# A change to a kernel

A Trainium2 kernel in raw Bass. Each change is traced through the code before it is run; then its result is given, and at the end why.

## The inputs

From the reference program:

~~~python
kernel_name = 'mk_prb_d1_jaxref_r4_3f738c'
~~~

The reference program's inputs, by name, type and shape:

~~~text
L0_attn_hidden_states: float32 [2, 1024, 1024]
L0_attn_q_weight: float32 [1024, 1024]
L0_attn_q_scale: float32 [1024]
L0_attn_k_weight: float32 [256, 1024]
L0_attn_k_scale: float32 [256]
L0_attn_v_weight: float32 [256, 1024]
L0_attn_v_scale: float32 [256]
L0_attn_o_weight: float32 [1024, 1024]
L0_attn_o_scale: float32 [1024]
L0_ffn_gate_w: int32 [1024, 3584]
L0_ffn_gate_z: int32 [8, 3584]
L0_ffn_gate_s: float32 [8, 3584]
L0_ffn_up_w: int32 [1024, 3584]
L0_ffn_up_z: int32 [8, 3584]
L0_ffn_up_s: float32 [8, 3584]
L0_ffn_down_w: int32 [3584, 1024]
L0_ffn_down_z: int32 [28, 1024]
L0_ffn_down_s: float32 [28, 1024]
~~~

## The kernel

This version passes the check below. Parts that the changes do not touch are left out, as marked.

~~~python
import concourse.bass as bass
from concourse import mybir
from contextlib import ExitStack
P = 128
T, H = 2048, 1024
S = 1024
KT = H // P
I = 3584
IT = I // P
PAIRS = IT // 2
D = 32
FQ, FK = 8, 2
# ... lines 13 to 16 left out
XS = 256.0
QB = 4096.0
MU = 16384.0
UNITS, STEPS = 32, 512
LEAD = 25
TILES = 3 * IT
HALVES = 2
RING = 4
FLOOR = 2.0 ** -60
RMAX = bass.bass_isa.ReduceOp.max
def round_of(u, kt):
    return 8 * u + kt
def duo_of(u, j, hp):
    return 8 * u + 2 * j + hp
EARLY_ROWS = [(2, 10, 0), (2, 11, 0)] + [(3, p, h) for p in range(9) for h in range(2)] + [(3, p, 0) for p in range(9, 12)]
EARLY = len(EARLY_ROWS)
def early_row(c, p, h):
# ... lines 34 to 39 stand in the diff
TURNS = (1, 2)
# ... lines 41 to 59 left out
    def inc(self, ins):
        self.n += 1
        return ins.then_inc(self.sem, 1)
    def value(self):
        return self.base + self.n
    def enter(self, start, i, per):
        self.base, self.n = start + i * per, 0
    def leave(self, total):
        self.base, self.n = 0, total
def layer_kernel(nc, x, wq, sq, wk, sk, wv, sv, wo, so, gw, gz, gs, uw, uz, us, dw, dz, ds, out, zscr, wscr, yscr, kscr, vscr, rscr):
    f32, f16, i32 = mybir.dt.float32, mybir.dt.float16, mybir.dt.int32
    ALU = mybir.AluOpType
    ACT = mybir.ActivationFunctionType
    AX = mybir.AxisListType.X
    add, sub, mult, amin, amax, iseq = ALU.add, ALU.subtract, ALU.mult, ALU.min, ALU.max, ALU.is_equal
    ctx = ExitStack()
    with ctx:
# ... lines 77 to 83 left out
        zone_b = zone[:, 64 * 256:139 * 256]
        def view(zone, kb, words, dt=f32):
            v = zone[:, kb * 256:kb * 256 + words]
            return v if dt == f32 else v.bitcast(dt)
# ... lines 88 to 103 left out
        mask = view(zone_b, 68, 512)
        def output(p):
            return rv2[:, p, :] if p < 2 else outs[:, p % 3, :]
        qz = view(zone_a, 0, 16384, f16).rearrange("p (g h c) -> p g h c", g=16, h=2)
# ... lines 108 to 110 left out
        kst = view(zone_b, 16, 1024, f16).rearrange("p (n c) -> p n c", n=2)
        prob = view(zone_b, 24, 8192).rearrange("p (n c) -> p n c", n=8)
        num = view(zone_b, 56, 1024).rearrange("p (n c) -> p n c", n=2)
        den = view(zone_b, 60, 1024).rearrange("p (n c) -> p n c", n=2)
        vst = view(zone_b, 68, 512).rearrange("p (n k d) -> p n k d", n=2, k=8)
        duo = [view(zone_b, kb, 1024) for kb in (64, 70, 8)]
        zone_d = zone_b[:, 74 * 256:75 * 256]
        mxs = zone_d[:, 0:64].rearrange("p (n h c) -> p n h c", n=2, h=2)
# ... lines 119 to 133 stand in the diff
        def x_half(hf):
# ... lines 135 to 141 left out
        id32 = sb("id32", [P, P])
        id16 = sb("id16", [P, P], f16)
# ... lines 144 to 146 left out
        tab = zone_c[:, 0:IT * 16].rearrange("p (t m g) -> p t m g", t=IT, m=2)
        dtab = zone_c[:, IT * 16:IT * 24].rearrange("p (t o) -> p t o", t=IT)
        cmx = zone_c[:, IT * 24:IT * 26].rearrange("p (t m) -> p t m", t=IT)
# ... lines 150 to 152 left out
        ssum, spar, cc = cols(0, 20), cols(20, 20), cols(40, 20)
# ... lines 154 to 156 left out
        cm, cmr, fac, gam = cols(140, 3), cols(143, 3), cols(146, 3), cols(149, 1)
# ... lines 158 to 167 stand in the diff
        def turn_bank(i):
# ... lines 169 to 189 stand in the diff
            def load_x(c):
# ... lines 191 to 240 left out
            def compact_sums(u):
                sp.wait_ge(s["evd_ok"], u + 1)
                for h in range(4):
                    sp.dma_start(dcp[32 * h:32 * h + 32, u % 2, :],
                                 den[32 * h:32 * h + 1, u % 2, :].rearrange("a (j i) -> a j i", i=16)
                                 ).then_inc(s[f"dc_in{u % 2}"], 16)
            def store_inverse(u):
                sp.wait_ge(s["rc_ok"], u + 1)
                sp.dma_start(rscr[u, :].rearrange("(p i) -> p i", i=16), dcp[:, u % 2, :]).then_inc(s["rs_out"], 16)
            def spread_inverse(u):
                sp.wait_ge(s["rs_out"], 16 * (u + 1))
                for h in range(4):
                    sp.dma_start(den[32 * h:32 * h + 32, u % 2, :], rscr[u, 512 * h:512 * h + 512].partition_broadcast(32)
                                 ).then_inc(s[f"rb_in{u % 2}"], 16)
# ... lines 255 to 266 left out
            sp.wait_ge(s["h2_ok"], 40)
# ... lines 268 to 273 stand in the diff
                    sp.wait_ge(s[f"weights{n % 4}"], 16 * (n // 4))
                sp.dma_start(wscr[t, m, :, :], zscr[t, m, :].partition_broadcast(P)).then_inc(s[f"preset{n % 4}"], 16)
            sp.wait_ge(s["z_out"], 16)
            for e in range(STEPS):
                u, k = e // 16, e % 16
                if e % 6 == 0 and e // 6 < TILES:
                    preset_weights(e // 6)
                if u % 2 == 0 and k == 2 and u + 2 < UNITS:
                    if u:
                        sp.wait_ge(s["pv_pe"], round_of(u, 0))
                    load_v(u // 2 + 1)
                if k == 7 and u:
                    compact_sums(u - 1)
                if k == 8 and u + 1 < UNITS:
                    load_m(u + 1)
                if k == 11 and u:
# ... lines 290 to 315 stand in the diff
                    src = wscr[j, 0:2, :, :].rearrange("m p c -> p m c")
                    dst = ring[:, buf, :].rearrange("p (m c) -> p m c", m=2)
                else:
                    oh, q = (j - IT) // (IT // 4), (j - IT) % (IT // 4)
                    src = wscr[4 * q:4 * q + 4, 2, :, 512 * oh:512 * oh + 512].rearrange("t p c -> p t c")
                    dst = ring[:, buf, :].rearrange("p (t c) -> p t c", t=4)
# ... lines 322 to 333 stand in the diff
            def rows_of(of, hf, n):
# ... lines 335 to 337 left out
                sp.dma_start(rows(hf, n), rows_of(x, hf, n)).then_inc(s[f"xr_in{n % 2}"], 16)
# ... lines 339 to 359 stand in the diff
                load_block(k)
            for oh in range(2):
                load_sums(0, oh)
            for k in range(dn_block(0, 0, 0) + RING, gu_block(1, 0) + RING):
                load_block(k)
# ... lines 365 to 387 left out
        def _(pool):
# ... lines 389 to 400 left out
            def add_pair(u, j, hp):
                n, e = duo_of(u, j, hp), 16 * u + 4 * j + hp
                pool.wait_ge(s["exp_ok"], 2 * (e + 3))
                if n == 2:
                    pool.wait_ge(s["kv_out"], 64)
                if n >= 3:
                    pool.wait_ge(s["dn_pe"], (n - 3) // 2 + 1)
                nc.gpsimd.tensor_tensor(duo[n % 3], prob[:, prob_slot(e), :], prob[:, prob_slot(e + 2), :], add).then_inc(s["sum_ok"], 1)
# ... lines 409 to 411 left out
            def tail_of(u):
                pool.wait_ge(s["oh_ok"], u + 1)
                c0 = 512 * (u % 2)
                nc.gpsimd.tensor_tensor(qz[:, u // 2, 1, c0:c0 + 512], num[:, u % 2, :], qz[:, u // 2, 0, c0:c0 + 512], sub
                                        ).then_inc(s["ol_ok"], 1)
            def add_weights(n):
                t, m = n // 3, n % 3
                pool.wait_ge(s[f"preset{n % 4}"], 16 * (n // 4 + 1))
                if m < 2:
                    src = (gw, uw)[m].rearrange("(g p) i -> p g i", p=P)[:, :, t * P:(t + 1) * P]
                    dst = wscr[t, m, :, :].rearrange("p (g c) -> p g c", g=KT)
# ... lines 423 to 432 stand in the diff
                    if u >= 2 and j == 0:
# ... lines 434 to 448 stand in the diff
                nc.gpsimd.tensor_copy(hT[:, t, 0, :], sil[:, t % 2, :]).then_inc(s["hi_ok"], 1)
                pool.wait_ge(s["hi_ok"], n + 1)
                nc.gpsimd.tensor_tensor(hT[:, t, 1, :], sil[:, t % 2, :], hT[:, t, 0, :], sub).then_inc(s["lo_ok"], 1)
            def add_attention(hf, oh, s2):
# ... lines 453 to 455 left out
                nc.gpsimd.tensor_tensor(to, to, sil[:, s2, :], add).then_inc(s["add_ok"], 1)
# ... lines 457 to 465 left out
        def _(act):
            A = nc.scalar.activation
# ... lines 468 to 547 left out
            for c in range(NC):
                i = 4 * (c + 1)
                for p in range(12):
# ... lines 551 to 560 left out
                    if c + 1 < NC:
# ... lines 562 to 579 left out
                        elif p == 10:
                            evac_low(i + 3)
                head(c, 11)
            def exp_step(e):
                if e == 6:
                    act.wait_ge(s["kv_out"], 64)
# ... lines 586 to 592 stand in the diff
                      scale=gam[:, 0:1]).then_inc(s["exp_ok"], 1)
            def evacuate_values(u):
                act.wait_ge(s["pv_pe"], round_of(u, 7) + 1)
                if u >= 2:
                    act.wait_ge(s["ol_ok"], u - 1)
                A(num[:, u % 2, :], ps[:, 6, :], ACT.Copy).then_inc(s["ev_ok"], 1)
            def evacuate_sums(u):
                act.wait_ge(s["dn_pe"], 4 * u + 4)
                if u >= 2:
                    act.wait_ge(s["mu_ok"], u - 1)
                A(den[:, u % 2, :], ps[:, 7, :], ACT.Copy).then_inc(s["evd_ok"], 1)
            def head_of(u):
# ... lines 605 to 610 stand in the diff
                u, k = e // 16, e % 16
                if e + 1 < STEPS:
# ... lines 613 to 615 left out
                if k == 5 and u:
# ... lines 617 to 646 stand in the diff
                act.wait_ge(s["first_pe"], v + 1)
                if g < KT - 1:
                    A(pair, pair, ACT.Copy, scale=tab[:, t, 0, g:g + 1]).then_inc(s["act_ok"], 1)
                else:
# ... lines 651 to 654 left out
                    A(sil[:, s2, :].rearrange("p (a c) -> p a c", a=2), pair, ACT.Silu,
                      scale=tab[:, t, 0, g:g + 1]).then_inc(s["act_ok"], 1)
# ... lines 657 to 678 left out
        def _(dve):
            V = nc.vector
            ch = Tally(s["chain"])
            def settle():
                dve.wait_ge(s["chain"], ch.value())
# ... lines 684 to 751 left out
            def channel_scales(a, b):
                ch.inc(V.tensor_scalar(cc[:, a:b], ssum[:, a:b], 1.0 / H, 1e-8, mult, amax))
                settle()
                ch.inc(V.tensor_tensor(cc[:, a:b], cc[:, a:b], spar[:, a:b], mult))
                settle()
                ch.inc(V.tensor_scalar(cc[:, a:b], cc[:, a:b], FMAX, -FMAX, amin, amax))
                settle()
# ... lines 759 to 777 left out
            def guard(y, r, f):
                ch.inc(V.tensor_scalar(r, y, 1e6, -1e6, amin, amax))
                ch.inc(V.tensor_scalar(f, y, 0.0, 0.0, mult, iseq))
                settle()
                dve.nop(nofuse=True)
                return V.copy_predicated(r, f, y)
# ... lines 784 to 805 left out
                    V.tensor_reduce(mxs[:, u % 2, half, i % 16:i % 16 + 1], ps[:, (2 * i + half) % 3, :], AX, amax).then_inc(s["max_ok"], 1)
            def top_max(u):
                dve.wait_ge(s["max_ok"], 32 * u + 32)
                V.tensor_reduce(mtop, mxs[:, u % 2, :, :].rearrange("p h c -> p c h"), AX, amax).then_inc(s["top_ok"], 1)
# ... lines 810 to 814 left out
                V.scalar_tensor_tensor(mrow[:, u % 2, 1, :], m, -1.0 / MU, mrow[:, u % 2, 0, :], mult, sub).then_inc(s["mrow_ok"], 1)
            def invert(u):
                dve.wait_ge(s[f"dc_in{u % 2}"], 64 * (u // 2 + 1))
                V.reciprocal(dcp[:, u % 2, :], dcp[:, u % 2, :]).then_inc(s["rc_ok"], 1)
            for c in range(NC):
                i = 4 * (c + 1)
                for p in range(12):
# ... lines 822 to 841 left out
                    guard_output(c, p)
# ... lines 843 to 848 stand in the diff
                u, k = e // 16, e % 16
                if e + LEAD < STEPS:
                    row_max(e + LEAD)
                if k == 6 and u + 1 < UNITS:
# ... lines 853 to 948 stand in the diff
                dve.wait_ge(s["second_pe"], v + 1)
                if g < KT - 1:
                    V.tensor_scalar(pair, pair, tab[:, t, 1, g:g + 1], None, mult).then_inc(s["dve_ok"], 1)
                else:
                    dve.wait_ge(s["act_ok"], v + 1)
                    h = sil[:, s2, :].rearrange("p (a c) -> p a c", a=2)
                    V.scalar_tensor_tensor(h, pair, tab[:, t, 1, g:g + 1], h, mult, mult).then_inc(s["dve_ok"], 1)
            def dve_down(hf, oh, it, s2):
# ... lines 957 to 959 left out
                if it < IT - 1:
                    V.tensor_scalar(pair, pair, dtab[:, it, o:o + 1], None, mult).then_inc(s["dve_ok"], 1)
# ... lines 962 to 988 left out
        def _(pe):
# ... lines 990 to 1048 left out
            def turn_values(c):
                for fv in range(2):
                    pe.wait_ge(s["r_ok"], 12 * c + fv + 1)
                    pe.wait_ge(s["xh_out" if fv == 0 else "xl_out"], 4 * (c + 1))
                    for t in range(4):
                        last = TR(ps[:, 6 + fv, t * P:(t + 1) * P], rv2[:, fv, t * P:(t + 1) * P], id32[:])
                    last.then_inc(s["v_pe"], 1)
            def key_scores(m):
                e, a = m // 2, m % 2
                u, kt, hp = e // 16, e % 16 // 2, e % 2
                if m % 32 == 0:
                    pe.wait_ge(s[f"m_in{u % 3}"], 32 * (u // 3 + 1))
                if m >= 3:
                    pe.wait_ge(s["exp_ok"], m - 2)
                MM(ps[:, 3 + m % 3, :], kst[0:98, u // 2 % 2, kt * P:(kt + 1) * P],
                   qst[u % 3][0:98, 2 * hp + a, :], start=True, stop=True).then_inc(s["st_pe"], 1)
            def values(u, kt):
                pe.wait_ge(s["exp_ok"], 2 * (16 * u + 2 * kt + 2))
                if kt == 0:
                    if u % 2 == 0:
                        pe.wait_ge(s[f"v_in{u // 2 % 2}"], 16 * (u // 4 + 1))
                    if u:
                        pe.wait_ge(s["ev_ok"], u)
                for h in range(4):
                    last = MM(ps[32 * h:32 * h + 32, 6, :], vst[:, u // 2 % 2, kt, :],
                              prob[:, prob_slot(2 * kt + h // 2), h % 2 * 512:(h % 2 + 1) * 512], start=(kt == 0), stop=(kt == 7))
# ... lines 1075 to 1081 stand in the diff
                        pe.wait_ge(s["evd_ok"], u)
                for h in range(4):
# ... lines 1084 to 1089 stand in the diff
            turn_high(1)
# ... lines 1091 to 1127 left out
            for e in range(STEPS):
# ... lines 1129 to 1135 left out
                if 2 * e + 4 < 2 * STEPS:
# ... lines 1137 to 1139 left out
                elif e % 4 == 0 and e >= 4:
                    t = e - 4
                    values(t // 16, t % 16 // 2 + 1)
                    if e >= 8:
# ... lines 1144 to 1183 stand in the diff
                    pe.wait_ge(s[f"wr_in{buf}"], 16 * (gu_block(hf, t) // RING + 1))
# ... lines 1185 to 1190 stand in the diff
                                      xT[:, hf, part, g, c * 512:(c + 1) * 512],
                                      start=(g == 0 and part == 0), stop=(part == 1), skip_group_check=(g > 0))
                    last.then_inc(s[done], 1)
            def pe_down(hf, oh, it, s2):
# ... lines 1195 to 1199 left out
                for m, freed, done in ((0, "act_ok", "first_pe"), (1, "dve_ok", "second_pe")):
                    pe.wait_ge(s[freed], v - 1)
                    o = 2 * s2 + m
                    for c in range(2):
                        for part in range(2):
                            last = MM(ps[:, 4 * s2 + 2 * m + c, :],
# ... lines 1206 to 1208 left out
                    last.then_inc(s[done], 1)
            def pe_turn(hf, n, s2, visits):
# ... lines 1211 to 1216 left out
                for b in range(4):
                    c0 = (4 * th + b) * P
# ... lines 1219 to 1225 stand in the diff
                        n = 2 * TURNS.index(j)
                        for th in range(2):
                            pe_turn(0, n + th, th, gu_visit(1, 2 * j + th, 0) - 1)
                    for g in range(KT):
                        for s2 in range(2):
                            if hf == 1 and j in TURNS and g == 0:
                                pe.wait_ge(s["turn_ok"], 4 * (2 * TURNS.index(j) + s2 + 1))
# ... lines 1233 to 1264 left out
~~~

## The check

Each version is built for the chip and then run in the instruction-level simulator with its race detector on. The run must end, and the outputs must be finite and agree with the reference within bounds. A version can fail by a data race, a semaphore race, a deadlock, NaN or inf, wrong values, a read of memory that it has not written, or a refusal by the build. The simulator fills memory that was never written with NaN and refuses most reads of bytes that still belong to an earlier tile.

## Change 1, to the kernel above

~~~diff
--- before.py
+++ after.py
@@ -34,6 +34,12 @@
     return [EARLY_ROWS.index((c, p, h))] if (c, p, h) in EARLY_ROWS else []
 def prob_slot(e):
     return (e + 2) % 8
+def by_vector(u, hp):
+    return u == UNITS - 1 and hp == 1
+OUTPUTS = 2 * 2 * FQ
+WO_GROUPS = ((0, 2), (2, 5), (5, 8))
+def wo_group(k):
+    return [a <= k < b for a, b in WO_GROUPS].index(True)
 GU_VISITS = 8 * IT
 DN_VISITS = 2 * 2 * IT
 HALF_VISITS = GU_VISITS + DN_VISITS
@@ -119,15 +125,16 @@
         mtop = zone_d[:, 64:80]
         ones = zone_d[:, 80:112]
         dcp = zone_d[:, 112:144].rearrange("p (n c) -> p n c", n=2)
-        woT = view(zone_b, 32, 4096, f16).rearrange("p (k c) -> p k c", k=KT)
-        woraw = view(zone_b, 48, 2048).rearrange("p (n c) -> p n c", n=2)
-        wosg = view(zone_b, 64, 1024, f16).rearrange("p (n c) -> p n c", n=2)
-        yo2 = view(zone_b, 64, 1024).rearrange("p (n c) -> p n c", n=2)
-        fino = view(zone_b, 68, 1024, i32).rearrange("p (n c) -> p n c", n=2)
-        ro = view(zone_b, 0, 2048).rearrange("p (n c) -> p n c", n=4)
-        snat_g = view(zone_b, 0, 1024)[0:IT, :].rearrange("t (g c) -> t g c", g=KT)
-        snat_u = view(zone_b, 4, 1024)[0:IT, :].rearrange("t (g c) -> t g c", g=KT)
-        snat_d = view(zone_b, 8, 1024)[0:IT, :]
+        woT = view(zone_b, 20, 4096, f16).rearrange("p (k c) -> p k c", k=FQ)
+        woraw = [view(zone_b, kb, 1024) for kb in (0, 12, 44, 48, 52, 12, 44, 8)]
+        wosg = view(zone_b, 16, 1024, f16).rearrange("p (n c) -> p n c", n=2)
+        yo2 = view(zone_b, 0, 1024).rearrange("p (n c) -> p n c", n=2)
+        fino = view(zone_b, 4, 1024, i32).rearrange("p (n c) -> p n c", n=2)
+        ro = view(zone_b, 36, 2048).rearrange("p (n c) -> p n c", n=4)
+        snat = view(zone_b, 20, 1024)
+        snat_g = snat[0:IT, :].rearrange("t (g c) -> t g c", g=KT)
+        snat_u = snat[32:32 + IT, :].rearrange("t (g c) -> t g c", g=KT)
+        snat_d = snat[64:64 + IT, :]
         hT = view(zone, 0, 28672, f16).rearrange("p (t h c) -> p t h c", t=IT, h=2)
         ring = view(zone, 112, 4096, f16).rearrange("p (n c) -> p n c", n=RING)
         sil = view(zone, 128, 2048).rearrange("p (n c) -> p n c", n=2)
@@ -158,10 +165,10 @@
         pmx, pmx2, pmr = (cols(190 + 28 * j, 28) for j in range(3))
         pmr2 = cols(60, 28)
         inv = view(zone_b, 12, 448).rearrange("p (t m g) -> p t m g", t=IT, m=2)
-        dinv = view(zone_b, 14, 224).rearrange("p (t o) -> p t o", t=IT)
-        few = view(zone_b, 15, 448, i32)
-        flo = view(zone_b, 17, 64)
-        own = view(zone_b, 18, 64)
+        dinv = view(zone_b, 12, 224).rearrange("p (t o) -> p t o", t=IT)
+        few = zone_b[:, 12 * 256 + 448:12 * 256 + 896].bitcast(i32)
+        flo = zone_b[:, 12 * 256 + 896:12 * 256 + 960]
+        own = zone_b[:, 12 * 256 + 960:12 * 256 + 1024]
         ps = ctx.enter_context(nc.psum_tensor("ps", [P, 8, 512], f32))
         def bank16(b):
             return ps[:, b, :].bitcast(f16)
@@ -169,21 +176,30 @@
             return 2 if i in (1, 3) else 6
         def output_bank(n):
             return n % 6 if n < 36 else 3 + n % 3
+        def attention_bank(n):
+            return n % 2 if n < 16 else 6 + n % 2
         names = """x_first0 x_first1 x_first2 x_first3 x_in1 x_in2 x_in3 w_in0 w_in1 w_in2 w_in3 w_in4 w_in5 w_in6 w_in7 par_in snat_in znat_in z_out ident sgn_done abs_done wT_pe wT_out
             stat_ok std_ok norm_ok xc_ok h_ok l_ok xh_pe xl_pe xh_out xl_out snat_pe z_ok pmx_ok pmr_ok
             cm_ok cmr_ok fac_ok chain
             qkv_pe y_ok mask_ok r_ok h2_ok lq_ok v_pe v_out
             kv_out q_in0 q_in1 q_in2 m_in0 m_in1 m_in2 k_in0 k_in1 v_in0 v_in1 const_ok
-            s_pe max_ok top_ok m_pe mrow_ok st_pe exp_ok pv_pe dn_pe sum_ok ev_ok evd_ok
+            s_pe max_ok top_ok m_pe mrow_ok sumv_ok tab_ok st_pe exp_ok pv_pe dn_pe sum_ok ev_ok evd_ok
             dc_in0 dc_in1 rc_ok rs_out rb_in0 rb_in1 mu_ok oh_ok ol_ok
             preset0 preset1 preset2 preset3 weights0 weights1 weights2 weights3 wgu_in0 wgu_in1 wd_in evb_ok
-            wo_in0 wo_in1 wosgn_ok woabs_ok woT_pe woT_out co_ok o_pe yo_ok ro_ok acc_ok
+            wo_in0 wo_in1 wo_in2 wo_in3 wosgn_ok woabs_ok woT_pe woT_out co_ok o_pe yo_ok ro_ok acc_ok
             y_out0 y_out1 y_out2 y_out3 wr_in0 wr_in1 wr_in2 wr_in3
             first_pe second_pe act_ok dve_ok hi_ok lo_ok add_ok y_in0 y_in1 y_in2 y_in3 xr_in0 xr_in1 turn_pe turn_ok out_ok""".split()
         s = {n: sem(n) for n in names}
         WSRC = [(wq, i * P) for i in range(FQ)] + [(wk, i * P) for i in range(FK)] + [(wv, i * P) for i in range(FK)]
         NW = len(WSRC)
         QKV = [10, 11] + list(range(10))
+        def wait_sum(engine, u, j, hp):
+            if by_vector(u, hp):
+                engine.wait_ge(s["sumv_ok"], j + 1)
+            elif u == UNITS - 1:
+                engine.wait_ge(s["sum_ok"], duo_of(u, 0, 0) + j + 1)
+            else:
+                engine.wait_ge(s["sum_ok"], duo_of(u, j, hp) + 1)
         block = ctx.enter_context(nc.Block())
         @block.sync
         def _(sp):
@@ -268,6 +284,16 @@
             sp.wait_ge(s["v_out"], 8)
             load_v(0)
             store_kv(1)
+            def load_tables():
+                sp.wait_ge(s["st_pe"], 32 * (UNITS - 2))
+                sp.dma_start(snat_g, gs.rearrange("g (t c) -> t g c", c=P)).then_inc(s["snat_in"], 16)
+                sp.dma_start(snat_u, us.rearrange("g (t c) -> t g c", c=P)).then_inc(s["snat_in"], 16)
+                sp.dma_start(snat_d, ds).then_inc(s["snat_in"], 16)
+            def load_wo(i):
+                if i >= 4:
+                    sp.wait_ge(s["wosgn_ok"], i - 3)
+                    sp.wait_ge(s["woabs_ok"], i - 3)
+                sp.dma_start(woraw[i], wo[i * P:(i + 1) * P, :]).then_inc(s[f"wo_in{i % 4}"], 16)
             def preset_weights(n):
                 t, m = n // 3, n % 3
                 if n >= 4:
@@ -290,26 +316,19 @@
                     store_inverse(u - 1)
                 if k == 13 and u:
                     spread_inverse(u - 1)
+                if u == UNITS - 2 and k == 1:
+                    load_tables()
+                if u == UNITS - 2 and k == 15:
+                    sp.wait_ge(s["st_pe"], 32 * u + 32)
+                    load_wo(0)
+                if u == UNITS - 1 and k == 3:
+                    sp.wait_ge(s["tab_ok"], 1)
+                    load_wo(1)
                 if k == 14 and u + 3 < UNITS:
                     sp.wait_ge(s["st_pe"], 32 * u + 32)
                     load_q(u + 3)
                     if u % 2 == 1:
                         load_k(u // 2 + 2)
-            compact_sums(UNITS - 1)
-            sp.wait_ge(s["pv_pe"], 8 * UNITS)
-            sp.wait_ge(s["dn_pe"], 4 * UNITS)
-            sp.dma_start(snat_g, gs.rearrange("g (t c) -> t g c", c=P)).then_inc(s["snat_in"], 16)
-            sp.dma_start(snat_u, us.rearrange("g (t c) -> t g c", c=P)).then_inc(s["snat_in"], 16)
-            sp.dma_start(snat_d, ds).then_inc(s["snat_in"], 16)
-            wo_sem = [s["wo_in0"], s["wo_in1"]]
-            for i in range(FQ):
-                if i == 2:
-                    store_inverse(UNITS - 1)
-                    spread_inverse(UNITS - 1)
-                if i >= 2:
-                    sp.wait_ge(s["wosgn_ok"], i - 1)
-                    sp.wait_ge(s["woabs_ok"], i - 1)
-                sp.dma_start(woraw[:, i % 2, :], wo[i * P:(i + 1) * P, :]).then_inc(wo_sem[i % 2], 16)
             def load_block(k):
                 hf, j, buf = k // HALF_BLOCKS, k % HALF_BLOCKS, k % RING
                 if j < IT:
@@ -322,12 +341,10 @@
                 if k >= RING:
                     sp.wait_ge(s["second_pe"], block_visit(k - RING) + 1)
                 sp.dma_start(dst, src).then_inc(s[f"wr_in{buf}"], 16)
-            def store_y(ot, m0, b):
-                for s2 in range(2):
-                    sp.wait_ge(s["acc_ok"], m0 + s2 + 3)
-                    sp.nop(nofuse=True)
-                    sp.dma_start(yscr[bass.ds(ot, 1), :, b * S + s2 * 512:b * S + s2 * 512 + 512].rearrange("a p c -> p (a c)"),
-                                 ro[:, 2 * b + s2, :]).then_inc(s[f"y_out{2 * b + s2}"], 16)
+            def store_y(n):
+                ot, b, s2 = n % 16 // 2, n // 16, n % 2
+                sp.wait_ge(s["acc_ok"], n + 1)
+                sp.dma_start(yscr[ot, :, b * S + s2 * 512:b * S + s2 * 512 + 512], ro[:, n % 4, :]).then_inc(s[f"y_out{n % 4}"], 16)
             def load_sums(hf, oh):
                 src = yscr[4 * oh:4 * oh + 4, :, hf * S:(hf + 1) * S].rearrange("o p c -> p o c")
                 sp.dma_start(sums(hf, oh), src).then_inc(s[f"y_in{2 * hf + oh}"], 16)
@@ -339,21 +356,44 @@
             def store_rows(hf, n):
                 sp.wait_ge(s["turn_ok"], 4 * (4 * hf + n) + 4)
                 sp.dma_start(rows_of(out, hf, n), rows(hf, n)).then_inc(s["out_ok"], 16)
-            for j in range(4):
-                sp.wait_ge(s[f"weights{j}"], 16 * (TILES // 4))
-            sp.wait_ge(s["woT_pe"], FQ)
-            sp.wait_ge(s["woabs_ok"], FQ)
-            load_block(0)
-            load_block(1)
-            for b in range(2):
-                if b == 1:
+            sp.wait_ge(s["pv_pe"], round_of(UNITS - 1, 5) + 1)
+            wait_sum(sp, UNITS - 1, 2, 1)
+            load_wo(2)
+            sp.wait_ge(s["pv_pe"], round_of(UNITS - 1, 6) + 1)
+            wait_sum(sp, UNITS - 1, 3, 0)
+            load_wo(3)
+            wait_sum(sp, UNITS - 1, 3, 1)
+            load_wo(4)
+            sp.wait_ge(s["wosgn_ok"], 2)
+            sp.wait_ge(s["woabs_ok"], 2)
+            load_wo(5)
+            compact_sums(UNITS - 1)
+            for n in range(OUTPUTS):
+                if n == 1:
+                    store_inverse(UNITS - 1)
+                elif n == 2:
+                    spread_inverse(UNITS - 1)
+                elif n == 3:
+                    sp.wait_ge(s["wosgn_ok"], 3)
+                    sp.wait_ge(s["woabs_ok"], 3)
+                    load_wo(6)
+                elif n == 5:
+                    sp.wait_ge(s["dn_pe"], 4 * UNITS)
+                    load_wo(7)
+                elif n == 12:
+                    for j in range(4):
+                        sp.wait_ge(s[f"weights{j}"], 16 * (TILES // 4))
+                    sp.wait_ge(s["wosgn_ok"], 5)
+                    sp.wait_ge(s["woabs_ok"], 5)
+                    load_block(0)
+                    load_block(1)
+                elif n == 18:
                     sp.wait_ge(s["ol_ok"], UNITS)
                     load_block(2)
                     load_block(3)
-                with sp.Fori(0, FQ) as ot:
-                    store_y(ot, ot * 2 + 16 * b, b)
+                store_y(n)
             for j in range(4):
-                sp.wait_ge(s[f"y_out{j}"], 16 * FQ + 16)
+                sp.wait_ge(s[f"y_out{j}"], 16 * (OUTPUTS // 4))
             for k in range(RING, gu_block(0, IT - 1) + 1):
                 load_block(k)
             for k in range(dn_block(0, 0, 0), dn_block(0, 0, 0) + RING):
@@ -423,10 +463,16 @@
                 else:
                     src, dst = dw[t * P:(t + 1) * P, :], wscr[t, m, :, :]
                 nc.gpsimd.dma_start(dst, src, accum_op=add, max_dma_last_dim=4096).then_inc(s[f"weights{n % 4}"], 16)
+            def common_maxima():
+                pool.wait_ge(s["pmx_ok"], 1)
+                nc.gpsimd.partition_all_reduce(pmr, pmx, P, RMAX).then_inc(s["pmr_ok"], 1)
+                pool.wait_ge(s["pmx_ok"], 2)
+                nc.gpsimd.partition_all_reduce(pmr2, pmx2, P, RMAX).then_inc(s["pmr_ok"], 1)
             for u in range(UNITS):
                 for j in range(4):
                     for hp in range(2):
-                        add_pair(u, j, hp)
+                        if not by_vector(u, hp):
+                            add_pair(u, j, hp)
                         n = duo_of(u, j, hp)
                         if n % 3 == 2 and n // 3 < TILES:
                             add_weights(n // 3)
@@ -434,15 +480,13 @@
                         divide(u - 2)
                     if u >= 2 and j == 2:
                         tail_of(u - 2)
+                    if u == UNITS - 2 and j == 3:
+                        common_maxima()
             for u in range(UNITS - 2, UNITS):
                 divide(u)
                 tail_of(u)
-            pool.wait_ge(s["pmx_ok"], 1)
-            nc.gpsimd.partition_all_reduce(pmr, pmx, P, RMAX).then_inc(s["pmr_ok"], 1)
-            pool.wait_ge(s["pmx_ok"], 2)
-            nc.gpsimd.partition_all_reduce(pmr2, pmx2, P, RMAX).then_inc(s["pmr_ok"], 1)
             for j in range(4):
-                pool.wait_ge(s[f"y_out{j}"], 16 * FQ + 16)
+                pool.wait_ge(s[f"y_out{j}"], 16 * (OUTPUTS // 4))
             def split_hidden(hf, t):
                 n = IT * hf + t
                 pool.wait_ge(s["dve_ok"], gu_visit(hf, t, KT - 1) + 1)
@@ -586,7 +630,7 @@
                 if e >= 8:
                     u, kt = (e - 8) // 16, (e - 8) % 16 // 2
                     act.wait_ge(s["pv_pe"], round_of(u, kt) + 1)
-                    act.wait_ge(s["sum_ok"], duo_of(u, kt // 2, e % 2) + 1)
+                    wait_sum(act, u, kt // 2, e % 2)
                 for m in (2 * e, 2 * e + 1):
                     act.wait_ge(s["st_pe"], m + 1)
                     A(prob[:, prob_slot(e), m % 2 * 512:(m % 2 + 1) * 512], ps[:, 3 + m % 3, :], ACT.Exp,
@@ -605,6 +649,18 @@
                 act.wait_ge(s["mu_ok"], u + 1)
                 c0 = 512 * (u % 2)
                 A(qz[:, u // 2, 0, c0:c0 + 512], num[:, u % 2, :], ACT.Copy).then_inc(s["oh_ok"], 1)
+            def output_signs(i):
+                act.wait_ge(s[f"wo_in{i % 4}"], 16 * (i // 4 + 1))
+                if i >= 2:
+                    act.wait_ge(s["woT_pe"], i - 1)
+                A(wosg[:, i % 2, :], woraw[i], ACT.Sign).then_inc(s["wosgn_ok"], 1)
+            def evac_attention(n):
+                ot = n % 16 // 2
+                act.wait_ge(s["o_pe"], n + 1)
+                if n >= 2:
+                    act.wait_ge(s["acc_ok"], n - 1)
+                act.wait_ge(s["co_ok"], wo_group(ot) + 1)
+                A(yo2[:, n % 2, :], ps[:, attention_bank(n), :], ACT.Copy, scale=cc[:, ot + 12:ot + 13]).then_inc(s["yo_ok"], 1)
             A(cols(152, 1), gam, ACT.Exp, scale=0.0)
             exp_step(0)
             for e in range(STEPS):
@@ -617,30 +673,20 @@
                     evacuate_sums(u - 1)
                 if k == 10 and u >= 2:
                     head_of(u - 2)
+                if u == UNITS - 1 and k == 5:
+                    output_signs(0)
             evacuate_values(UNITS - 1)
-            evacuate_sums(UNITS - 1)
-            head_of(UNITS - 2)
-            wo_sem = [s["wo_in0"], s["wo_in1"]]
-            for i in range(FQ):
-                if i == 4:
+            output_signs(1)
+            for n in range(OUTPUTS):
+                if n % 2 == 1 and 2 <= (n + 3) // 2 < FQ:
+                    output_signs((n + 3) // 2)
+                evac_attention(n)
+                if n == 0:
+                    evacuate_sums(UNITS - 1)
+                    head_of(UNITS - 2)
+                elif n == 4:
                     head_of(UNITS - 1)
-                act.wait_ge(wo_sem[i % 2], 16 * (i // 2 + 1))
-                if i >= 2:
-                    act.wait_ge(s["woT_pe"], i - 1)
-                A(wosg[:, i % 2, :], woraw[:, i % 2, :], ACT.Sign).then_inc(s["wosgn_ok"], 1)
-            act.wait_ge(s["co_ok"], 1)
-            act.sem_inc(s["yo_ok"], 2)
-            def act_oproj(ot, m0):
-                for s2 in range(2):
-                    act.wait_ge(s["o_pe"], m0 + s2 + 1)
-                    act.wait_ge(s["acc_ok"], m0 + s2 + 1)
-                    act.nop(nofuse=True)
-                    A(yo2[:, s2, :], ps[:, s2, :], ACT.Copy,
-                      scale=cc[:, bass.ds(ot + 12, 1)]).then_inc(s["yo_ok"], 1)
-            for b in range(2):
-                with act.Fori(0, FQ) as ot:
-                    act_oproj(ot, ot * 2 + 16 * b)
-            act.wait_ge(s["acc_ok"], 2 + 32)
+            act.wait_ge(s["tab_ok"], 1)
             def act_gate(hf, t, g):
                 v, s2 = gu_visit(hf, t, g), t % 2
                 pair = ps[:, 4 * s2:4 * s2 + 2, :]
@@ -843,6 +889,80 @@
                     if p >= 3:
                         tail(c, p - 1)
                 tail(c, 11)
+            def add_pair(u, j, hp):
+                n, e = duo_of(u, j, hp), 16 * u + 4 * j + hp
+                dve.wait_ge(s["exp_ok"], 2 * (e + 3))
+                dve.wait_ge(s["dn_pe"], (n - 3) // 2 + 1)
+                V.tensor_tensor(duo[n % 3], prob[:, prob_slot(e), :], prob[:, prob_slot(e + 2), :], add).then_inc(s["sumv_ok"], 1)
+            def limited(table, sizes, wide, mask):
+                ch.inc(V.scalar_tensor_tensor(sizes, table, -1.0, table, mult, amax))
+                settle()
+                ch.inc(V.tensor_tensor(mask, sizes, wide, ALU.is_lt))
+                settle()
+                dve.nop(nofuse=True)
+                ch.inc(V.copy_predicated(table, mask, wide))
+                settle()
+            def table_sizes():
+                dve.wait_ge(s["snat_pe"], 1)
+                dve.wait_ge(s["m_in1"], 32 * 11)
+                ch.inc(V.tensor_scalar(tab.rearrange("p t m g -> p m g t"),
+                                       ps[:, 0, 0:448].rearrange("p (m g t) -> p m g t", m=2, g=KT), 1.0 / XS, None, mult))
+                ch.inc(V.tensor_copy(dtab.rearrange("p t o -> p o t"), ps[:, 1, 0:224].rearrange("p (o t) -> p o t", o=FQ)))
+                settle()
+                ch.inc(V.tensor_reduce(cmx, tab, AX, amax, apply_absolute_value=True))
+                settle()
+                V.tensor_copy(pmx, cmx[:, :, 0]).then_inc(s["pmx_ok"], 1)
+                V.tensor_copy(pmx2, cmx[:, :, 1]).then_inc(s["pmx_ok"], 1)
+            def table_quotients():
+                flat = tab.rearrange("p t m g -> p (t m) g")
+                floor, kept, few2 = flo[:, 0:56], own[:, 0:56], few.rearrange("p (a g) -> p a g", g=KT)
+                most = cmx.rearrange("p t m -> p (t m)")
+                ch.inc(V.tensor_scalar(floor, most, FLOOR, 1e-36, mult, amax))
+                ch.inc(V.tensor_scalar(kept, most, 0.0, None, ALU.not_equal))
+                settle()
+                limited(flat, inv.rearrange("p t m g -> p (t m) g"), floor.unsqueeze(2).broadcast_to([P, 56, KT]), few2)
+                ch.inc(V.reciprocal(inv, tab))
+                settle()
+                ch.inc(V.tensor_tensor(tab[:, :, :, 0:KT - 1], tab[:, :, :, 0:KT - 1], inv[:, :, :, 1:KT], mult))
+                ch.inc(V.tensor_tensor(tab[:, :, :, KT - 1], tab[:, :, :, KT - 1], kept.rearrange("p (t m) -> p t m", m=2), mult))
+                dve.wait_ge(s["pmr_ok"], 2)
+                ch.inc(V.tensor_tensor(pmr, pmr, pmr2, mult))
+                settle()
+                ch.inc(V.tensor_scalar(pmr, pmr, XS * XS, 1e-30, mult, amax))
+                settle()
+                ch.inc(V.reciprocal(pmx, pmr))
+                settle()
+                ch.inc(V.scalar_tensor_tensor(tab[:, :, 1, KT - 1], pmx, 2.0 ** -12, tab[:, :, 1, KT - 1], mult, mult))
+                ch.inc(V.tensor_scalar(pmr, pmr, 2.0 ** 12, None, mult))
+                settle()
+                ch.inc(V.tensor_tensor(dtab, dtab, pmr.unsqueeze(2).broadcast_to([P, IT, FQ]), mult))
+                settle()
+                by_tile = dtab.rearrange("p t o -> p o t")
+                dmx, dfl, dkept = cmx.rearrange("p t m -> p (t m)")[:, 0:FQ], flo[:, 56:64], own[:, 56:64]
+                ch.inc(V.tensor_reduce(dmx, by_tile, AX, amax, apply_absolute_value=True))
+                settle()
+                ch.inc(V.tensor_scalar(dfl, dmx, FLOOR, 1e-36, mult, amax))
+                ch.inc(V.tensor_scalar(dkept, dmx, 0.0, None, ALU.not_equal))
+                settle()
+                limited(dtab, dinv, dfl.unsqueeze(1).broadcast_to([P, IT, FQ]), few[:, 0:224].rearrange("p (t o) -> p t o", t=IT))
+                ch.inc(V.reciprocal(dinv, dtab))
+                settle()
+                ch.inc(V.tensor_tensor(dtab[:, 0:IT - 1, :], dtab[:, 0:IT - 1, :], dinv[:, 1:IT, :], mult))
+                ch.inc(V.tensor_tensor(dtab[:, IT - 1, :], dtab[:, IT - 1, :], dkept, mult))
+                settle()
+                dve.sem_inc(s["tab_ok"], 1)
+            def output_magnitude(i):
+                dve.wait_ge(s[f"wo_in{i % 4}"], 16 * (i // 4 + 1))
+                V.tensor_reduce(ssum[:, 12 + i:13 + i], woraw[i], AX, add,
+                                apply_absolute_value=True).then_inc(s["woabs_ok"], 1)
+            def output_scales(group):
+                a, b = WO_GROUPS[group]
+                dve.wait_ge(s["woabs_ok"], b)
+                channel_scales(12 + a, 12 + b)
+                V.tensor_scalar(cc[:, 12 + a:12 + b], cc[:, 12 + a:12 + b], fac[:, 2:3], None, mult).then_inc(s["co_ok"], 1)
+            def evac_output_weights(i):
+                dve.wait_ge(s["woT_pe"], i + 1)
+                V.tensor_copy(woT[:, i, :], bank16(2 + i % 2)).then_inc(s["woT_out"], 1)
             for i in range(EARLY, LEAD):
                 row_max(i)
             for e in range(STEPS):
@@ -853,96 +973,50 @@
                     top_max(u + 1)
                 if k == 7 and u + 1 < UNITS:
                     split_rows(u + 1)
+                if u == UNITS - 2 and k == 9:
+                    table_sizes()
                 if k == 10 and u:
                     invert(u - 1)
-            wo_sem = [s["wo_in0"], s["wo_in1"]]
-            def output_magnitude(i):
-                dve.wait_ge(wo_sem[i % 2], 16 * (i // 2 + 1))
-                V.tensor_reduce(ssum[:, 12 + i:13 + i], woraw[:, i % 2, :], AX, add,
-                                apply_absolute_value=True).then_inc(s["woabs_ok"], 1)
-            invert(UNITS - 1)
-            for i in range(2):
-                output_magnitude(i)
-            for i in range(FQ):
-                if i >= 2:
-                    output_magnitude(i)
-                dve.wait_ge(s["woT_pe"], i + 1)
-                V.tensor_copy(woT[:, :, i * P:(i + 1) * P],
-                              bank16(2 + i % 2).rearrange("p (k c) -> p k c", k=KT)).then_inc(s["woT_out"], 1)
-            dve.wait_ge(s["woabs_ok"], FQ)
-            channel_scales(12, 20)
-            ch.inc(V.tensor_scalar(fac[:, 2:3], cmr[:, 2:3], 256.0 * 1024.0 / QB, None, mult))
-            settle()
-            V.tensor_scalar(cc[:, 12:20], cc[:, 12:20], fac[:, 2:3], None, mult).then_inc(s["co_ok"], 1)
-            dve.wait_ge(s["snat_pe"], 1)
-            ch.inc(V.tensor_scalar(tab.rearrange("p t m g -> p m g t"),
-                                   ps[:, 6, 0:448].rearrange("p (m g t) -> p m g t", m=2, g=KT), 1.0 / XS, None, mult))
-            ch.inc(V.tensor_copy(dtab.rearrange("p t o -> p o t"), ps[:, 7, 0:224].rearrange("p (o t) -> p o t", o=FQ)))
-            settle()
-            ch.inc(V.tensor_reduce(cmx, tab, AX, amax, apply_absolute_value=True))
-            settle()
-            V.tensor_copy(pmx, cmx[:, :, 0]).then_inc(s["pmx_ok"], 1)
-            V.tensor_copy(pmx2, cmx[:, :, 1]).then_inc(s["pmx_ok"], 1)
-            def limited(table, sizes, wide, mask):
-                ch.inc(V.scalar_tensor_tensor(sizes, table, -1.0, table, mult, amax))
-                settle()
-                ch.inc(V.tensor_tensor(mask, sizes, wide, ALU.is_lt))
-                settle()
-                dve.nop(nofuse=True)
-                ch.inc(V.copy_predicated(table, mask, wide))
-                settle()
-            flat = tab.rearrange("p t m g -> p (t m) g")
-            floor, kept, few2 = flo[:, 0:56], own[:, 0:56], few.rearrange("p (a g) -> p a g", g=KT)
-            most = cmx.rearrange("p t m -> p (t m)")
-            ch.inc(V.tensor_scalar(floor, most, FLOOR, 1e-36, mult, amax))
-            ch.inc(V.tensor_scalar(kept, most, 0.0, None, ALU.not_equal))
-            settle()
-            limited(flat, inv.rearrange("p t m g -> p (t m) g"), floor.unsqueeze(2).broadcast_to([P, 56, KT]), few2)
-            ch.inc(V.reciprocal(inv, tab))
-            settle()
-            ch.inc(V.tensor_tensor(tab[:, :, :, 0:KT - 1], tab[:, :, :, 0:KT - 1], inv[:, :, :, 1:KT], mult))
-            ch.inc(V.tensor_tensor(tab[:, :, :, KT - 1], tab[:, :, :, KT - 1], kept.rearrange("p (t m) -> p t m", m=2), mult))
-            dve.wait_ge(s["pmr_ok"], 2)
-            ch.inc(V.tensor_tensor(pmr, pmr, pmr2, mult))
-            settle()
-            ch.inc(V.tensor_scalar(pmr, pmr, XS * XS, 1e-30, mult, amax))
-            settle()
-            ch.inc(V.reciprocal(pmx, pmr))
-            settle()
-            ch.inc(V.scalar_tensor_tensor(tab[:, :, 1, KT - 1], pmx, 2.0 ** -12, tab[:, :, 1, KT - 1], mult, mult))
-            ch.inc(V.tensor_scalar(pmr, pmr, 2.0 ** 12, None, mult))
-            settle()
-            ch.inc(V.tensor_tensor(dtab, dtab, pmr.unsqueeze(2).broadcast_to([P, IT, FQ]), mult))
-            settle()
-            by_tile = dtab.rearrange("p t o -> p o t")
-            dmx, dfl, dkept = cmx.rearrange("p t m -> p (t m)")[:, 0:FQ], flo[:, 56:64], own[:, 56:64]
-            ch.inc(V.tensor_reduce(dmx, by_tile, AX, amax, apply_absolute_value=True))
-            settle()
-            ch.inc(V.tensor_scalar(dfl, dmx, FLOOR, 1e-36, mult, amax))
-            ch.inc(V.tensor_scalar(dkept, dmx, 0.0, None, ALU.not_equal))
-            settle()
-            limited(dtab, dinv, dfl.unsqueeze(1).broadcast_to([P, IT, FQ]), few[:, 0:224].rearrange("p (t o) -> p t o", t=IT))
-            ch.inc(V.reciprocal(dinv, dtab))
-            settle()
-            ch.inc(V.tensor_tensor(dtab[:, 0:IT - 1, :], dtab[:, 0:IT - 1, :], dinv[:, 1:IT, :], mult))
-            ch.inc(V.tensor_tensor(dtab[:, IT - 1, :], dtab[:, IT - 1, :], dkept, mult))
-            settle()
-            dve.sem_inc(s["acc_ok"], 2)
-            for j in range(4):
-                dve.sem_inc(s[f"y_out{j}"], 16)
-            cho = ch.value()
-            def dve_oproj(ot, m0, b):
-                for s2 in range(2):
-                    dve.wait_ge(s["yo_ok"], m0 + s2 + 3)
-                    dve.wait_ge(s[f"y_out{2 * b + s2}"], ot * 16 + 16)
-                    dve.wait_ge(s["acc_ok"], m0 + s2 + 1)
-                    guard(yo2[:, s2, :], ro[:, 2 * b + s2, :], fino[:, s2, :]).then_inc(s["acc_ok"], 1)
-            for b in range(2):
-                with dve.Fori(0, FQ) as ot:
-                    ch.enter(cho + 32 * b, ot, 4)
-                    dve_oproj(ot, ot * 2 + 16 * b, b)
-                    assert ch.n == 4
-            ch.leave(cho + 64)
+                if u == UNITS - 2 and k == 11:
+                    table_quotients()
+                    ch.inc(V.tensor_scalar(fac[:, 2:3], cmr[:, 2:3], 256.0 * 1024.0 / QB, None, mult))
+                    settle()
+                if u == UNITS - 1:
+                    if k == 2:
+                        output_magnitude(0)
+                    elif k == 8:
+                        output_magnitude(1)
+                        output_scales(0)
+                    elif k == 9:
+                        evac_output_weights(0)
+                    if by_vector(u, 1) and k % 4 == 3:
+                        add_pair(u, k // 4, 1)
+            def guard_attention(n):
+                dve.wait_ge(s["yo_ok"], n + 1)
+                if n >= 4:
+                    dve.wait_ge(s[f"y_out{n % 4}"], 16 * (n // 4))
+                if n >= 2:
+                    dve.wait_ge(s["acc_ok"], n - 1)
+                guard(yo2[:, n % 2, :], ro[:, n % 4, :], fino[:, n % 2, :]).then_inc(s["acc_ok"], 1)
+            for j in (2, 3):
+                for hp in range(2):
+                    wait_sum(dve, UNITS - 1, j, hp)
+            for n in range(OUTPUTS):
+                guard_attention(n)
+                if n % 2 == 0 and n // 2 + 1 < FQ:
+                    evac_output_weights(n // 2 + 1)
+                if n == 0:
+                    output_magnitude(2)
+                elif n == 1:
+                    output_magnitude(3)
+                    invert(UNITS - 1)
+                elif n == 2:
+                    output_magnitude(4)
+                    output_scales(1)
+                elif n in (3, 5, 7):
+                    output_magnitude(5 + (n - 3) // 2)
+                    if n == 7:
+                        output_scales(2)
             def dve_up(hf, t, g):
                 v, s2 = gu_visit(hf, t, g), t % 2
                 pair = ps[:, 4 * s2 + 2:4 * s2 + 4, :]
@@ -1075,7 +1149,8 @@
                 last.then_inc(s["pv_pe"], 1)
             def pair_sums(u, j):
                 n = duo_of(u, j, 0)
-                pe.wait_ge(s["sum_ok"], n + 2)
+                for hp in range(2):
+                    wait_sum(pe, u, j, hp)
                 if j == 0:
                     pe.wait_ge(s["mrow_ok"], min(u + 2, UNITS))
                     if u:
@@ -1084,6 +1159,22 @@
                     last = MM(ps[32 * h:32 * h + 32, 7, :], ones, duo[(n + h // 2) % 3][:, h % 2 * 512:(h % 2 + 1) * 512],
                               start=(j == 0), stop=(j == 3))
                 last.then_inc(s["dn_pe"], 1)
+            def turn_tables():
+                pe.wait_ge(s["snat_in"], 48)
+                pe.wait_ge(s["max_ok"], 2 * STEPS)
+                for m, (nat, p0) in enumerate(((snat_g, 0), (snat_u, 32))):
+                    for g in range(KT):
+                        TR(ps[:, 0, m * 224 + g * IT:m * 224 + (g + 1) * IT], nat[:, g, :], id32[p0:p0 + IT, p0:p0 + IT])
+                for o in range(FQ):
+                    last = TR(ps[:, 1, o * IT:(o + 1) * IT], snat_d[:, o * P:(o + 1) * P], id32[64:64 + IT, 64:64 + IT])
+                last.then_inc(s["snat_pe"], 1)
+            def turn_output_weights(i):
+                pe.wait_ge(s["wosgn_ok"], i + 1)
+                if i >= 2:
+                    pe.wait_ge(s["woT_out"], i - 1)
+                for t in range(KT):
+                    last = TR(bank16(2 + i % 2)[:, t * P:(t + 1) * P], wosg[:, i % 2, t * P:(t + 1) * P], id16[:])
+                last.then_inc(s["woT_pe"], 1)
             turn_weights(0)
             turn_weights(1)
             turn_high(0)
@@ -1144,40 +1235,35 @@
                         pair_sums((e - 8) // 16, (e - 8) % 16 // 4)
                 elif k == 7 and u + 1 < UNITS:
                     maxima_rows(u + 1)
+                if u == UNITS - 2 and k == 9:
+                    turn_tables()
+                if u == UNITS - 1 and k == 9:
+                    turn_output_weights(0)
             values(UNITS - 1, 7)
-            pair_sums(UNITS - 1, 2)
-            pair_sums(UNITS - 1, 3)
-            pe.wait_ge(s["ev_ok"], UNITS)
-            pe.wait_ge(s["evd_ok"], UNITS)
-            pe.wait_ge(s["snat_in"], 48)
-            for m, nat in enumerate((snat_g, snat_u)):
-                for g in range(KT):
-                    TR(ps[:, 6, m * 224 + g * IT:m * 224 + (g + 1) * IT], nat[:, g, :], id32[0:IT, 0:IT])
-            for o in range(FQ):
-                last = TR(ps[:, 7, o * IT:(o + 1) * IT], snat_d[:, o * P:(o + 1) * P], id32[0:IT, 0:IT])
-            last.then_inc(s["snat_pe"], 1)
-            for i in range(FQ):
-                pe.wait_ge(s["wosgn_ok"], i + 1)
-                if i >= 2:
-                    pe.wait_ge(s["woT_out"], i - 1)
-                for t in range(KT):
-                    last = TR(bank16(2 + i % 2)[:, t * P:(t + 1) * P], wosg[:, i % 2, t * P:(t + 1) * P], id16[:])
-                last.then_inc(s["woT_pe"], 1)
-            pe.wait_ge(s["woT_out"], FQ)
-            def pe_oproj(ot, m0, b):
-                for s2 in range(2):
-                    pe.wait_ge(s["yo_ok"], m0 + s2 + 1)
-                    pe.nop(nofuse=True)
-                    for kt in range(KT):
-                        for part in range(2):
-                            last = MM(ps[:, s2, :], woT[:, kt, bass.ts(ot, P)],
-                                      qz[:, 8 * b + kt, part, s2 * 512:(s2 + 1) * 512],
-                                      start=(kt == 0 and part == 0), stop=(kt == KT - 1 and part == 1))
-                    last.then_inc(s["o_pe"], 1)
-            for b in range(2):
-                pe.wait_ge(s["ol_ok"], UNITS // 2 * (b + 1))
-                with pe.Fori(0, FQ) as ot:
-                    pe_oproj(ot, ot * 2 + 16 * b, b)
+            def attend_output(n):
+                ot, b, s2 = n % 16 // 2, n // 16, n % 2
+                if b == 0:
+                    pe.wait_ge(s["woT_out"], ot + 1)
+                if 2 <= n < 16 or n >= 18:
+                    pe.wait_ge(s["yo_ok"], n - 1)
+                for kt in range(KT):
+                    for part in range(2):
+                        last = MM(ps[:, attention_bank(n), :], woT[:, ot, kt * P:(kt + 1) * P],
+                                  qz[:, 8 * b + kt, part, s2 * 512:(s2 + 1) * 512],
+                                  start=(kt == 0 and part == 0), stop=(kt == KT - 1 and part == 1))
+                last.then_inc(s["o_pe"], 1)
+            pe.wait_ge(s["ol_ok"], UNITS // 2)
+            for n in range(OUTPUTS):
+                if n == 16:
+                    pe.wait_ge(s["ol_ok"], UNITS)
+                    pe.wait_ge(s["ev_ok"], UNITS)
+                    pe.wait_ge(s["evd_ok"], UNITS)
+                attend_output(n)
+                if n == 0:
+                    pair_sums(UNITS - 1, 2)
+                    pair_sums(UNITS - 1, 3)
+                if n % 2 == 0 and n // 2 + 1 < FQ:
+                    turn_output_weights(n // 2 + 1)
             def pe_gate_up(hf, t, g):
                 v, s2, buf = gu_visit(hf, t, g), t % 2, gu_block(hf, t) % RING
                 if g == 0:
@@ -1185,6 +1271,8 @@
                 for m, freed, done in ((0, "act_ok", "first_pe"), (1, "dve_ok", "second_pe")):
                     if v >= 2:
                         pe.wait_ge(s[freed], v - 1)
+                    elif (v, m) == (1, 1):
+                        pe.wait_ge(s["yo_ok"], OUTPUTS)
                     for c in range(2):
                         for part in range(2):
                             last = MM(ps[:, 4 * s2 + 2 * m + c, :], ring[:, buf, m * H + g * P:m * H + (g + 1) * P],
@@ -1219,7 +1307,6 @@
                     for o in range(4):
                         last = TR(ps[:, 4 * s2 + b, o * P:(o + 1) * P], sums(hf, oh)[:, o, c0:c0 + P], id32[:])
                     last.then_inc(s["turn_pe"], 1)
-            pe.wait_ge(s["yo_ok"], 2 + 32)
             for hf in range(HALVES):
                 for j in range(PAIRS):
                     if hf == 1 and j in TURNS:
~~~

### Trace

1. Hunks in order.
- Top: `by_vector`, `OUTPUTS = 32`, `WO_GROUPS`, `wo_group`.
- Views: woT kb 20-36, woraw list, wosg 16-20, yo2 0-4, fino 4-8, ro 36-44, snat 20-24 on partitions 0/32/64. inv, few, flo and own pack into kb 12-16, with dinv over inv.
- `attention_bank`, new semaphores, `wait_sum`.
- SP: `load_tables`, `load_wo`, unrolled `store_y`, `load_block` at n = 12 and 18.
- Pool: skips the vector pairs, `common_maxima` in u=30, new y_out count.
- ACT: `wait_sum`, `output_signs`, `evac_attention`.
- DVE: own `add_pair`, tables in u=30, `guard_attention`.
- PE: `turn_tables`, `turn_output_weights`, `attend_output`, and one yo_ok wait in `pe_gate_up`.

2. Sum counts. For u=31 Pool adds only hp=0, so sum_ok after pair j is 248+j+1, which is what `duo_of(u, 0, 0) + j + 1` asks. DVE gives sumv_ok j+1. The duo slots for n=248..255 are 2,0,1,2,0,1,2,0. DVE's n=249 waits dn_pe >= 124, the reader of n=246; n=255 waits 127, the reader of n=252. Pool's n=252 waits 125, the reader of n=249. The mixed writers are ordered through PE.

3. Can DVE in u=31 stall the loop? At k=3 it needs exp_ok 1000 (exp of local step 3) and dn_pe 124, from PE local step 4. ACT first needs sumv_ok 1 at local step 9, so neither holds the other. At k=7 it needs dn_pe 125 (PE step 8), and ACT needs sumv_ok 2 only at step 13. At k=9 it needs woT_pe 1 (PE step 9), fed by `output_signs(0)` at ACT k=5. At k=11 it needs dn_pe 126 (PE step 12). At k=15 it needs dn_pe 127, from `pair_sums(31,2)` after `attend_output(0)`. That attend needs woT_out 1 (given at k=9) and ol_ok 16. No cycle.

4. Tables in u=30. SP loads at k=1 after st_pe 960, which frees the q buffer of unit 29. PE at k=9 waits snat_in 48 and max_ok 1024; the last row_max is issued at e=486, k=6, so that count is reachable. DVE then waits m_in1 >= 352, which is load 31 (31//3+1 = 11), issued by SP at k=8. Pool enters `common_maxima` after its pairs of j=3, so exp_ok 992 is needed; the exps of u=30 wait on nothing behind DVE k=11. SP's store at k=11 needs invert(29), issued at DVE k=10. tab_ok arrives before SP's k=3 wait can matter to anything earlier. No cycle here either.

5. What held kb 20-24 and 12-16 before? The q views are left out, so the owner cannot be named. The waits fit a q buffer freed after unit 29, and woraw[0] at kb 0 waits st_pe 992, freeing unit 30's. zone_c's other tenants are likewise unprinted; the m_in1 wait fits mrow there.

6. Operand legality of `turn_tables`: K=28 at bases 0, 32, 64 with identity slices `id32[p0:p0 + IT, p0:p0 + IT]` on the same partitions. The values equal an identity block. Bank 0 is however written from row tile 0 and then row tile 32. The Trainium skill's PSUM page states that two TensorE writes from different row tiles of one tiling mode into one bank and quadrant raise a collision on the chip. The printed lines put no wait between them. Whether the simulator's detector models concurrent row tiles, when both are in-order work of one engine, is not shown. This stays open.

7. Prob reuse. Local steps 8..15 sit in slots 2,3,4,5,6,7,0,1. load_wo(2) at kb 44 (slot 5, step 11) waits values kt=5 and pair (2,1). load_wo(3) at slot 6 waits kt=6 and pair (3,0). load_wo(4) at slot 7 waits pair (3,1), with kt=6 already waited. ro covers slots 3 and 4; DVE waits all pairs of j=2,3 and then yo_ok, behind o_pe, behind every values matmul. woT[2..7] takes slots 0-2 only after the same waits and woT_pe. woraw[7] at kb 8 is duo[2], last read by the final pair sum, closed by dn_pe 128.

8. Reused woraw and wosg. wosg[0] is written at u=31 over kst half 0, while unit 31 reads half 31//2%2 = 1. wosg[1] waits until pv_pe 256, after all scores. load_wo(5) waits signs and magnitudes 2, load_wo(6) waits 3, load_wo(7) waits 4. Each wo_in semaphore has one load in flight, because load i+4 waits for the sign of i.

9. Projection loop. n=0: PE attends and then pair sums; ACT evacuates 0, then sums 31, then head 30; DVE guards 0 and evacuates woT[1]. n=2: PE needs woT_out 2 and yo_ok 1, both present. ACT n=4 (ot=2, group 1) needs co_ok 2, given at DVE n=2 after magnitude 4, whose load precedes SP's loop. ACT n=10 (ot=5) needs co_ok 3, given at DVE n=7; load 7 is issued at SP n=5. PE turn(7) at n=12 needs wosgn_ok 8, from ACT n=11. n=14 needs woT_out 8, from DVE n=12. Head 31 at ACT n=4 needs divide(31), from the spread at SP n=2, after invert at DVE n=1 and compact after evd_ok 32. All reachable.

10. Banks. n<16 alternate 0 and 1, and yo_ok n-1 guards reuse; n=16, 17 take 6 and 7 after ev_ok and evd_ok 32. Turning weights 1 into bank 3 waits wosgn_ok 2, behind every exp. Visit 0 writes banks 0-3: yo_ok 30 and woT_out 8 are already waited. Visit 1 writes 4,5 then 6,7, closed by `pe.wait_ge(s["yo_ok"], OUTPUTS)`.

11. Guards and stores. ro[n%4] waits y_out 16*(n//4), total 128 each, equal to the final waits of SP and Pool. fino and yo2 reuse wait acc_ok n-1. yo2 over woraw[0] needs co_ok 1, behind woabs_ok 2. Chain counts now come from each `ch.inc`, so dropping `leave` changes no value.

12. Layout: woT[:, i, t*P] holds input tile t of output tile i, and PE reads `woT[:, ot, kt * P:(kt + 1) * P]`; this agrees. ring 0,1 (kb 48-56) wait signs and magnitudes 5. ring 2,3 overlay num and den and wait ol_ok 32. sil no longer meets yo2; its duo readers are ended by dn_pe 128. hT waits every y_out.

13. Table scratch: inv is last read before several settles ahead of dinv, few is inside its 448 words, and pmx is overwritten only after pmr_ok 2. woraw[1] at kb 12 waits tab_ok.

14. Weighing: no cycle, no miscount and no unordered overlap was found in printed lines. The riskiest points are the two row tiles in bank 0 (possible conflict) and the unprinted owner of kb 20-24. The riskiest new access with a closing line is woraw[2..4] over prob, closed by the pv_pe and `wait_sum` waits before each load. The forecast is a pass, with a race as the second guess.

Verdict before the run: it passes the check (chance of passing: 75 in 100).

### Result

The version failed with a data race.

~~~text
PsumBankConflict: PSUM bank conflict (core 0): PE WRITE(ps) and the earlier PE WRITE(ps) both use PSUM bank 0, partitions 0-31, and nothing orders them: the earlier instruction is PE instruction #4659 and engine PE is only synchronized with PE instructions through #4640. PSUM collision: two Tensor Engine matmuls from different row tiles (stationary operands at SBUF partitions 0 and 32, tiling mode 32x128) write the same PSUM bank quadrant (partitions 0-127 and 0-127) without ordering. The PE array runs different row tiles of one tiling mode concurrently; on trn2 this is NRT error 1004 (PSUM_COLLISION) at 4 or more fp32 columns per matmul and silently wrong sums at 1-2 columns.
Prior Instruction I-20761 :  PE Matmult out=[dt.float32@ps_set+196:[[4096, 128], [1, 28]]] in=[dt.float32@id32_set:[[128, 28], [1, 28]], dt.float32@zone_set+22400:[[35584, 28], [1, 128]]] start_tensor_calc=True stop_tensor_calc=True is_transpose=True tile_size=(32, 128) tile_position=(0, 0) 
Current Instruction I-20762 :  PE Matmult out=[dt.float32@ps_set+224:[[4096, 128], [1, 28]]] in=[dt.float32@id32_set+4128:[[128, 28], [1, 28]], dt.float32@zone_set+1160192:[[35584, 28], [1, 128]]] start_tensor_calc=True stop_tensor_calc=True is_transpose=True tile_size=(32, 128) tile_position=(32, 0) 
~~~

## Trying a fix

Step 6 found this fault. Instructions I-20761 and I-20762 are the last `snat_g` transpose (row tile 0, column 196) and the first `snat_u` one (row tile 32, column 224), both into bank 0. The repair waits for `snat_g`'s transposes between them.

~~~diff
--- before.py
+++ after.py
@@ -904,5 +904,5 @@
                 settle()
             def table_sizes():
-                dve.wait_ge(s["snat_pe"], 1)
+                dve.wait_ge(s["snat_pe"], 2)
                 dve.wait_ge(s["m_in1"], 32 * 11)
                 ch.inc(V.tensor_scalar(tab.rearrange("p t m g -> p m g t"),
@@ -1164,6 +1164,9 @@
                 pe.wait_ge(s["max_ok"], 2 * STEPS)
                 for m, (nat, p0) in enumerate(((snat_g, 0), (snat_u, 32))):
+                    if m:
+                        last.then_inc(s["snat_pe"], 1)
+                        pe.wait_ge(s["snat_pe"], 1)
                     for g in range(KT):
-                        TR(ps[:, 0, m * 224 + g * IT:m * 224 + (g + 1) * IT], nat[:, g, :], id32[p0:p0 + IT, p0:p0 + IT])
+                        last = TR(ps[:, 0, m * 224 + g * IT:m * 224 + (g + 1) * IT], nat[:, g, :], id32[p0:p0 + IT, p0:p0 + IT])
                 for o in range(FQ):
                     last = TR(ps[:, 1, o * IT:(o + 1) * IT], snat_d[:, o * P:(o + 1) * P], id32[64:64 + IT, 64:64 + IT])
~~~

PE now waits for its eighth `snat_g` transpose before row tile 32 writes bank 0; row tile 64 writes bank 1 only. `snat_pe` ends at 2, and DVE waits for 2, so it still reads both banks complete. PE's wait depends only on work already issued, so it cannot deadlock. A left-out waiter on `snat_pe` is unlikely. The larger risk is a later fault that this stop hid, since the projection had not yet run. Chance of passing: 77 in 100.

The patched version passed the check.

The pass bears out the cause and the unprinted assumption that nothing left out waits on `snat_pe`; the patched version was not run on a chip. The patch cures the fault: row tile 32 starts its writes to bank 0 after row tile 0 has completed its own. It gives up the overlap of those two sets of transposes. Putting `snat_u` in a bank of its own, with DVE's read following, would also keep the row tiles apart if a bank is free then; the printed lines do not show every user of the banks.

## Why change 1 failed

The deciding rule is in the Trainium skill's PSUM page: software must keep two row tiles from writing one bank and quadrant at the same time, and disjoint columns do not help. Before the change all three tables started at partition 0 and used `id32[0:IT, 0:IT]`, hence one row tile. A chip would be harmed: each transpose writes 28 fp32 columns, well above the width from which that page measures an error.

The trace in hindsight. Step 6 found the exact pair and the right rule, then left it open whether the detector models concurrent row tiles "when both are in-order work of one engine". Step 14 reduced this to a "possible conflict" and wrote that no unordered overlap was found in printed lines. That is false, since the pair of step 6 is one.

The assumption was that in-order issue on one engine might count as ordering. The Trainium skill's TensorE page shows why it does not: matmuls in different row tiles run concurrently, about 4 ns apart at the start. The two `p0` values and `ps[:, 0, ...]` for both values of `m` settled the case from the printed lines.

The counts of steps 2 and 4 hold. The unprinted owner of kb 20-24 in step 5 was no evidence of a fault, and the patched version passed with that placement unchanged.

To carry over. When transposes or matmuls are moved to operands at different 32-partition starts, give row tiles of one tiling mode that write the same partition quadrants separate PSUM banks, or put a completion wait or an explicit drain between them; disjoint columns and TensorE program order do not separate them. A bank newly used for this also needs its next writer to wait for the reader.
